# A change to a kernel

A Trainium2 kernel in Tile. Each change is traced through the code before it is run; then its result is given, and at the end why.

## The inputs

From the reference program:

~~~python
kernel_name = 'mk_gnn_preln_d1_gnn_r8_1a2732'
def setup_inputs(seed: int=0):
    np.random.seed(seed)
    _w = jnp.asarray
    def _rec_inputs():
        import jax
        import jax.numpy as jnp
        _gk = jax.random.key(seed)
        x = -0.0001394 + 0.9999 * jax.random.normal(jax.random.fold_in(_gk, 1), (6250, 768), jnp.float32)
        src = jax.random.randint(jax.random.fold_in(_gk, 2), (100000,), 0, 6250, jnp.int32)
        dst = jax.random.randint(jax.random.fold_in(_gk, 3), (100000,), 0, 6250, jnp.int32)
        _o = jnp.argsort(dst, stable=True)
        src = src[_o]
        dst = dst[_o]
        return (x, src, dst)
    x, src, dst = _rec_inputs()
    def _L0_gnn_setup():
        import jax, jax.numpy as jnp
        import numpy as np
        N = 6250
        E = 200000
        IN_DIM = 768
        HID = 256
        OUT_DIM = 768
        HEADS = 4
        NEG_SLOPE = 0.2
        def gat_conv(x, src, dst, W, a_src, a_dst, bias, heads):
            n = x.shape[0]
            h = (x @ W).reshape(n, heads, -1)
            alpha_s = (h * a_src[None]).sum(-1)
            alpha_d = (h * a_dst[None]).sum(-1)
            e = jax.nn.leaky_relu(alpha_s[src] + alpha_d[dst], NEG_SLOPE)
            m = jax.ops.segment_max(e, dst, num_segments=n)
            e = jnp.exp(e - m[dst])
            denom = jax.ops.segment_sum(e, dst, num_segments=n)
            alpha = e / (denom[dst] + 1e-16)
            out = jax.ops.segment_sum(h[src] * alpha[:, :, None], dst, num_segments=n)
            return out.reshape(n, -1) + bias
        key = jax.random.key(seed)
        ks = jax.random.split(key, 12)
        C1 = HID // HEADS
        x = jax.random.normal(ks[0], (N, IN_DIM), dtype=jnp.float32)
        edge_index = jax.random.randint(ks[1], (2, E), 0, N, dtype=jnp.int64)
        sc = lambda f: 1.0 / np.sqrt(f)
        W1 = jax.random.normal(ks[2], (IN_DIM, HEADS * C1), jnp.float32) * sc(IN_DIM)
        a_src1 = jax.random.normal(ks[3], (HEADS, C1), jnp.float32) * sc(C1)
        a_dst1 = jax.random.normal(ks[4], (HEADS, C1), jnp.float32) * sc(C1)
        b1 = jnp.zeros((HEADS * C1,), jnp.float32)
        W2 = jax.random.normal(ks[5], (HID, HID), jnp.float32) * sc(HID)
        a_src2 = jax.random.normal(ks[6], (1, HID), jnp.float32) * sc(HID)
        a_dst2 = jax.random.normal(ks[7], (1, HID), jnp.float32) * sc(HID)
        b2 = jnp.zeros((HID,), jnp.float32)
        Wm1 = jax.random.normal(ks[8], (HID, HID), jnp.float32) * sc(HID)
        bm1 = jnp.zeros((HID,), jnp.float32)
        Wm2 = jax.random.normal(ks[9], (HID, OUT_DIM), jnp.float32) * sc(HID)
        bm2 = jnp.zeros((OUT_DIM,), jnp.float32)
        return {'x': x, 'edge_index': edge_index, 'W1': W1, 'a_src1': a_src1, 'a_dst1': a_dst1, 'b1': b1, 'W2': W2, 'a_src2': a_src2, 'a_dst2': a_dst2, 'b2': b2, 'Wm1': Wm1, 'bm1': bm1, 'Wm2': Wm2, 'bm2': bm2}
    _L0_gnn_all = _L0_gnn_setup()
    _L0_gnn_in = {k: v for k, v in _L0_gnn_all.items() if k in ('W1', 'a_src1', 'a_dst1', 'b1', 'W2', 'a_src2', 'a_dst2', 'b2', 'Wm1', 'bm1', 'Wm2', 'bm2')}
    del _L0_gnn_all
    return {'x': x, 'src': src, 'dst': dst, 'L0_gnn_W1': _L0_gnn_in['W1'], 'L0_gnn_a_src1': _L0_gnn_in['a_src1'], 'L0_gnn_a_dst1': _L0_gnn_in['a_dst1'], 'L0_gnn_b1': _L0_gnn_in['b1'], 'L0_gnn_W2': _L0_gnn_in['W2'], 'L0_gnn_a_src2': _L0_gnn_in['a_src2'], 'L0_gnn_a_dst2': _L0_gnn_in['a_dst2'], 'L0_gnn_b2': _L0_gnn_in['b2'], 'L0_gnn_Wm1': _L0_gnn_in['Wm1'], 'L0_gnn_bm1': _L0_gnn_in['bm1'], 'L0_gnn_Wm2': _L0_gnn_in['Wm2'], 'L0_gnn_bm2': _L0_gnn_in['bm2']}
~~~

## The kernel

This version passes the check below. Parts that the changes do not touch are left out, as marked.

~~~python
from contextlib import ExitStack
from types import SimpleNamespace
import concourse.bass as bass
import concourse.tile as tile
from concourse import mybir
from concourse.bass import ds
from concourse.masks import make_identity
from concourse._compat import with_exitstack
F32 = mybir.dt.float32
BF16 = mybir.dt.bfloat16
I32 = mybir.dt.int32
AF = mybir.ActivationFunctionType
ALU = mybir.AluOpType
AX = mybir.AxisListType
P = 128
N = 6250
E = 100000
IN_DIM = 768
HID = 256
OUT_DIM = 768
SLOPE = 0.2
EPS = 1e-5
BIG = 1e30
NT = -(-N // P)
NQ = 4 * NT
TPG = 4
NG = NQ
LEAD = 2 * P
EP = NG * TPG * P
NET = NG * TPG
FIRST = LEAD // P
LAST = -(-(LEAD + E) // P)
NU = NG // 2
AHEAD = 10
PAD_DST = 1 << 20
LIMIT = 20.0
TPC = 8
CH = P * TPC
NCH = EP // CH
@with_exitstack
def kernel_body(
    ctx: ExitStack,
    tc: tile.TileContext,
    x: bass.AP,
    xT: bass.AP,
    src_cols: bass.AP,
    dst_cols: bass.AP,
    dst_rows: bass.AP,
    W1: bass.AP,
    W1T: bass.AP,
    A1: bass.AP,
    b1: bass.AP,
    W2: bass.AP,
    W2T: bass.AP,
    A2: bass.AP,
    b2: bass.AP,
    Wm1: bass.AP,
    bm1: bass.AP,
    Wm2: bass.AP,
    bm2: bass.AP,
    out: bass.AP,
):
    nc = tc.nc
    KI = IN_DIM // P
    KH = HID // P
    def pool(name, bufs, **kw):
        return ctx.enter_context(tc.tile_pool(name=name, bufs=bufs, **kw))
    const = pool("const", 1)
    dram = pool("dram", 1, space=bass.MemoryType.DRAM)
    edges_stack = ExitStack()
    ps = edges_stack.enter_context(tc.tile_pool(name="ps", bufs=2, space=bass.MemoryType.PSUM))
    def bcast(src, n, off=0):
        return bass.AP(tensor=src.tensor, offset=src.offset + off, ap=[[0, P], [1, n]])
    ident = const.tile([P, P], F32, name="ident")
    make_identity(nc, ident)
    iota = const.tile([P, P], F32, name="iota")
    nc.gpsimd.iota(iota, pattern=[[1, P]], base=0, channel_multiplier=0,
                   allow_small_or_imprecise_dtypes=True)
    pidx = const.tile([P, 1], F32, name="pidx")
    nc.gpsimd.iota(pidx, pattern=[[0, 1]], base=0, channel_multiplier=1,
                   allow_small_or_imprecise_dtypes=True)
    wbase = const.tile([P, NG, TPG], F32, name="wbase")
    nc.gpsimd.iota(wbase, pattern=[[32, NG], [0, TPG]], base=-64, channel_multiplier=0,
                   allow_small_or_imprecise_dtypes=True)
    iota_ps = ps.tile([P, P], F32, name="iota_ps", bufs=1)
    nc.vector.tensor_copy(iota_ps, iota)
    eps_c = const.tile([P, 1], F32, name="eps_c")
    nc.vector.memset(eps_c, EPS)
    ones_c = const.tile([P, 1], F32, name="ones_c")
    nc.vector.memset(ones_c, 1.0)
    keep = const.tile([P, 4], F32, name="keep")
# ... lines 92 to 94 left out
    src_i = const.tile([P, NET], I32, name="src_i")
    dst_f = const.tile([P, NET], F32, name="dst_f")
    dcol = const.tile([P, NET], F32, name="dcol")
    dmod_d = dram.tile([NCH, CH], BF16, name="dmod_d")
    flags = const.tile([P, 4], F32, name="flags")
    heads = {1: 4, 2: 1}
    RW = {1: 4 * (HID // 4 + 1), 2: HID + 2}
    TW = {1: RW[1] + 4, 2: RW[2]}
    table, sd = {}, {}
    for layer, H in heads.items():
        table[layer] = dram.tile([NT * P, TW[layer]], F32, name=f"table{layer}")
        sd[layer] = const.tile([P, NT, 2 * H], F32, name=f"sd{layer}")
    def with_scores(ps, wp, W, WT, A, K, H, name):
        loaded = weights_in(wp, WT, A, K, H, name)
        w = wp.tile([P, K, HID + 2 * H], F32, name=name)
        nc.sync.dma_start(w[:, :, :HID], W.rearrange("(k p) f -> p k f", p=P))
        scores_in(ps, w, *loaded, K, H)
        return w
    def weights_in(wp, WT, A, K, H, name):
        a = wp.tile([P, KH, 2 * H], F32, name=f"{name}a")
        nc.scalar.dma_start(a, A.rearrange("(j p) h -> p j h", p=P))
        wt = wp.tile([P, KH, K * P], F32, name=f"{name}T")
        nc.sync.dma_start(wt, WT.rearrange("(j p) f -> p j f", p=P))
        return wt, a
    def scores_in(ps, w, wt, a, K, H):
        p = ps.tile([P, K, 2 * H], F32, name="aps", tag="e")
        for k in range(K):
            for j in range(KH):
                nc.tensor.matmul(p[:, k], wt[:, j, k * P:(k + 1) * P], a[:, j],
                                 start=(j == 0), stop=(j == KH - 1))
        nc.vector.tensor_copy(w[:, :, HID:], p)
    def runs(n):
        return [(a, b) for a, b in ((0, n // 16 * 16), (n // 16 * 16, n)) if a < b]
    def load_x(xp, i):
        n = min(P, N - i * P)
        t = xp.tile([P, IN_DIM], F32, name="xt", tag="xt")
        if n < P:
            nc.vector.memset(t, 0.0)
        for a, b in runs(n):
            nc.sync.dma_start(t[a:b], x[i * P + a:i * P + b])
        return t, n
    def heads_row(row):
        return row[:, :RW[1]].rearrange("p (h c) -> p h c", h=4)
    def edge_places(ones):
        dst_i = ones.tile([P, NET], I32, name="dst_i")
        dri = ones.tile([NCH, CH], I32, name="dri")
        for to, of in ((dst_i, dst_cols), (dri, dst_rows), (src_i, src_cols)):
            nc.sync.dma_start(to, of)
            yield
            yield
        for layer in bT:
            with nc.allow_non_contiguous_dma(reason="256 numbers"):
                nc.sync.dma_start(bT[layer], {1: b1, 2: b2}[layer].rearrange("(k p) -> p k", p=P))
            yield
        drm = ones.tile([NCH, CH], BF16, name="drm")
        for d, n, w, to, f in ((dst_i, P, NET, dcol, dst_f), (dri, NCH, CH, drm, None)):
            m = ones.tile([n, w], I32, name=f"m{n}")
            nc.vector.tensor_scalar(m, d, P - 1, None, ALU.bitwise_and)
            yield
            if f is None:
                f = ones.tile([n, w], F32, name=f"f{n}")
            nc.vector.tensor_copy(f, d)
            yield
            far = ones.tile([n, w], F32, name=f"far{n}")
            nc.vector.tensor_scalar(far, f, float(N), 256.0, ALU.is_ge, ALU.mult)
            yield
            nc.vector.tensor_add(to, far, m)
            yield
        nc.sync.dma_start(dmod_d, drm)
    bT = {layer: const.tile([P, KH], F32, name=f"bT{layer}") for layer in (1, 2)}
    gp = edges_stack.enter_context(tc.tile_pool(name="gathered", bufs=AHEAD + 2))
    rowsp = edges_stack.enter_context(tc.tile_pool(name="rows", bufs=3))
    maskp = edges_stack.enter_context(tc.tile_pool(name="masks", bufs=5))
    mask_d = dram.tile([NU * P, 8 * P], BF16, name="mask_d")
    edges_stack.enter_context(tc.manual_schedule())
    with tc.tile_pool(name="w1p", bufs=1) as wp, tc.tile_pool(name="x1", bufs=6) as xp, \
            tc.tile_pool(name="wk1", bufs=3) as wk, tc.tile_pool(name="once", bufs=1) as ones:
        xs, xTs, means, cents, rs = {}, {}, {}, {}, {}
        def fetch_x(i):
            xs[i], _ = load_x(xp, i)
        def fetch_xT(i):
            xTs[i] = xp.tile([P, KI, P], F32, name="xTt")
            nc.sync.dma_start(xTs[i], xT[i].rearrange("p (k n) -> p k n", k=KI))
        def moments(i):
            xt = xs.pop(i)
            stats = wk.tile([P, 2, nc.vector.BN_STATS_DIM], F32, name="stats")
            for j in range(2):
                nc.vector.bn_stats(stats[:, j], xt[:, j * 384:(j + 1) * 384])
            mv = wk.tile([P, 2], F32, name="mv")
            nc.vector.bn_aggr(mv, stats)
            std = wk.tile([P, 1], F32, name="std")
            nc.scalar.activation(std, mv[:, 1:2], AF.Sqrt, bias=eps_c)
            rstd = wk.tile([P, 1], F32, name="rstd", bufs=4)
            means[i] = mv, std, rstd
        def spread_means(i):
            mv, _, rstd = means[i]
            m_ps = ps.tile([P, P], F32, name="mean_ps", tag="n")
            nc.tensor.matmul(m_ps, mv[:, 0:1].to_broadcast([P, P]), ident, start=True, stop=True)
            means[i] = m_ps, rstd
        def centre(i):
            m_ps, rstd = means.pop(i)
            c = wk.tile([P, KI, P], F32, name="cent")
            nc.vector.tensor_sub(c, xTs.pop(i), m_ps.unsqueeze(1).to_broadcast([P, KI, P]))
            r = wk.tile([P, KI, P], F32, name="r")
            nc.scalar.activation(r, c, AF.Relu)
            rs[i] = r, rstd
        def features1(i):
            r, rstd = rs.pop(i)
            h_ps = ps.tile([P, HID + 8], F32, name="h_ps", tag="o", bufs=3)
            for k in range(KI):
                nc.tensor.matmul(h_ps, r[:, k], w1[:, k], start=(k == 0), stop=(k == KI - 1))
            return h_ps, rstd
        def keep1(i, h_ps, rstd):
            row = wk.tile([P, TW[1]], F32, name="row")
            nc.gpsimd.memset(heads_row(row)[:, :, HID // 4:], 1.0)
            nc.scalar.activation(heads_row(row)[:, :, :HID // 4],
                                 h_ps[:, :HID].rearrange("p (h c) -> p h c", h=4), AF.Copy,
                                 scale=rstd)
            nc.scalar.activation(sd[1][:, i], h_ps[:, HID:], AF.Copy, scale=rstd)
            nc.gpsimd.tensor_copy(row[:, RW[1]:], sd[1][:, i, :4])
            nc.sync.dma_start(table[1][i * P:(i + 1) * P], row)
        fetch_x(0)
        loaded = weights_in(wp, W1T, A1, KI, 4, "w1")
        fetch_xT(0)
        w1 = wp.tile([P, KI, HID + 8], F32, name="w1")
        nc.sync.dma_start(w1[:, :, :HID], W1.rearrange("(k p) f -> p k f", p=P))
        for i in range(1, 5):
            fetch_x(i)
            fetch_xT(i)
        pieces = edge_places(ones)
        for i in range(-3, NT):
            if i == 0:
                scores_in(ps, w1, *loaded, KI, 4)
            if 0 <= i:
                if i + 5 < NT:
                    fetch_x(i + 5)
                    fetch_xT(i + 5)
                h = features1(i)
            if i + 3 < NT:
                moments(i + 3)
            if 0 <= i + 2 < NT:
                _, std, rstd = means[i + 2]
                nc.vector.reciprocal(rstd, std)
                spread_means(i + 2)
            if 0 <= i + 1 < NT:
                centre(i + 1)
            if 0 <= i:
                keep1(i, *h)
                if i >= 1:
                    next(pieces, None)
    def prepare(wk, layer, H):
        s, d = sd[layer][:, :, :H], sd[layer][:, :, H:]
        rho = wk.tile([P, NT, H], F32, name="rho")
        nc.scalar.activation(rho, d, AF.Exp, scale=SLOPE - 1.0)
        parts = wk.tile([P, NT, H, 3], BF16, name="parts")
        nc.vector.tensor_copy(parts[:, :, :, 0], rho)
        r1 = wk.tile([P, NT, H], F32, name="r1")
        nc.vector.tensor_sub(r1, rho, parts[:, :, :, 0])
        nc.vector.tensor_copy(parts[:, :, :, 1], r1)
        r2 = wk.tile([P, NT, H], F32, name="r2")
        nc.vector.tensor_sub(r2, r1, parts[:, :, :, 1])
        nc.vector.tensor_copy(parts[:, :, :, 2], r2)
        win = wk.tile([P, NG + 4, 3 * H], BF16, name="win")
        pv = parts.rearrange("p n h k -> p n (h k)").unsqueeze(2)
        for q in range(4):
            r = slice(32 * q, 32 * q + 32)
            to = win[r, q:q + NG].rearrange("p (n j) k -> p n j k", j=4)
            of = pv[r].to_broadcast([32, NT, 4, 3 * H])
            if q % 2:
                nc.scalar.activation(to, of, AF.Copy)
            else:
                nc.vector.tensor_copy(to, of)
        nc.vector.memset(win[64:96, 0:2], 0.0)
        nc.vector.memset(win[96:128, 0:3], 0.0)
        nc.vector.memset(win[0:32, NG:NG + 4], 0.0)
        e1 = wk.tile([P, NT, H], F32, name="e1")
        nc.scalar.activation(e1, s, AF.Exp)
        e2 = wk.tile([P, NT, H], F32, name="e2")
        nc.scalar.activation(e2, s, AF.Exp, scale=SLOPE)
        v = wk.tile([P, NT, H], F32, name="v")
        nc.vector.tensor_mul(v, e2, rho)
        own = wk.tile([P, NT, H], F32, name="own")
        nc.vector.tensor_max(own, v, e1)
        nc.vector.tensor_reduce(flags[:, layer - 1:layer], sd[layer].rearrange("p n k -> p (n k)"),
                                AX.X, ALU.max, apply_absolute_value=True)
        return SimpleNamespace(win=win, own=own)
    drow, mask = {}, {}
    def fetch_rows(r):
        if r < NET // 16:
            drow[r] = rowsp.tile([P, 16 * P], BF16, name="drow")
            nc.sync.dma_start(drow[r], bcast(dmod_d, 16 * P, r * 16 * P))
    def fetch_mask(u):
        if u < NU:
            mask[u] = maskp.tile([P, 8 * P], BF16, name="mask")
            nc.sync.dma_start(mask[u], mask_d[u * P:(u + 1) * P])
    def layer_edges(layer, H, node, pre, matched):
        C = HID // H
        with tc.tile_pool(name=f"eg{layer}", bufs=2) as eg, \
                tc.tile_pool(name=f"hw{layer}", bufs=4) as hwp, \
                tc.tile_pool(name=f"sum{layer}", bufs=4) as sums, \
                tc.tile_pool(name=f"sm{layer}", bufs=4) as sm:
            G, hot, e_ps, o_ps = {}, {}, {}, {}
            def tiles(g):
                return range(max(TPG * g, FIRST) - TPG * g, min(TPG * g + TPG, LAST) - TPG * g)
            def gather(g):
                if not 0 <= g < NG:
                    return
                G[g] = gp.tile([P, TPG, max(TW.values())], F32, name="G")[:, :, :TW[layer]]
                for t in tiles(g):
                    k = TPG * g + t
                    nc.gpsimd.indirect_dma_start(
                        out=G[g][:, t], out_offset=None, in_=table[layer],
                        in_offset=bass.IndirectOffsetOnAxis(ap=src_i[:, k:k + 1], axis=0))
            def both(u):
                return tiles(2 * u)[0], TPG + tiles(2 * u + 1)[-1] + 1
            def make_mask(u):
                if not 0 <= u < NU:
                    return
                if layer == 2:
                    return fetch_mask(u + 1)
                a, b = (t * P for t in both(u))
                mask[u] = maskp.tile([P, 8 * P], BF16, name="mask")
                if u == 0:
                    nc.vector.memset(mask[u][:, :a], 0.0)
                at = u % 2 * 8 * P
                nc.vector.tensor_scalar(mask[u][:, a:b], drow[u // 2][:, at + a:at + b], pidx, None,
                                        ALU.is_equal)
                nc.sync.dma_start(mask_d[u * P:(u + 1) * P], mask[u])
            def make_hot(g):
                if layer == 2 or not 0 <= g < NG:
                    return
                T = tiles(g)
                k, n = TPG * g + T[0], len(T)
                hot[g] = eg.tile([P, TPG, P], F32, name="hot", bufs=3)
                nc.vector.tensor_tensor(
                    hot[g][:, T[0]:T[0] + n], iota_ps.unsqueeze(1).to_broadcast([P, n, P]),
                    dcol[:, k:k + n].unsqueeze(2).to_broadcast([P, n, P]), ALU.is_equal)
            def meet(u):
                if not 0 <= u < NU:
                    return
                e_ps[u] = ps.tile([P, 8, 6 * H], F32, name="e_ps", tag="e")
                m = mask.pop(u)
                for t in range(*both(u)):
                    nc.tensor.matmul(e_ps[u][:, t, :3 * H], m[:, t * P:(t + 1) * P],
                                     pre.win[:, 2 * u + t // TPG + 1], start=True, stop=True)
            def join(u):
                if not 0 <= u < NU:
                    return
                T = slice(*both(u))
                nc.vector.tensor_reduce(
                    e_ps[u][:, T, 3 * H:4 * H],
                    e_ps[u][:, T, :3 * H].rearrange("p t (h k) -> p t h k", k=3), AX.X, ALU.add)
            def pair(g, p):
                if 2 * p not in tiles(g):
                    return
                T = slice(2 * p, 2 * p + 2)
                sc = G[g][:, T, RW[1]:] if layer == 1 else G[g][:, T, HID:HID + 1]
                e1 = sm.tile([P, 2, H], F32, name="e1")
                nc.scalar.activation(e1, sc, AF.Exp)
                e2 = sm.tile([P, 2, H], F32, name="e2")
                nc.scalar.activation(e2, sc, AF.Exp, scale=SLOPE)
                at = TPG * (g % 2) + 2 * p
                rho, v, w = (e_ps[g // 2][:, at:at + 2, k * H:(k + 1) * H] for k in range(3, 6))
                nc.vector.tensor_mul(v, e2, rho)
                if layer == 2:
                    w = sm.tile([P, 2, H], F32, name="w")
                    nc.vector.tensor_max(w, v, e1)
                    hw = hwp.tile([P, 2, P], F32, name="hw")
                    for t in range(2):
                        k = TPG * g + 2 * p + t
                        nc.vector.tensor_scalar(hw[:, t], iota_ps, dcol[:, k:k + 1], w[:, t],
                                                ALU.is_equal, ALU.mult)
                else:
                    nc.vector.tensor_max(w, v, e1)
                    hw = hwp.tile([P, 2, H, C + 1], F32, name="hw")
                    nc.vector.tensor_mul(
                        hw, G[g][:, T, :RW[1]].rearrange("p t (h c) -> p t h c", h=H),
                        w.unsqueeze(3).to_broadcast([P, 2, H, C + 1]))
                if g not in o_ps:
                    o_ps[g] = ps.tile([P, RW[layer]], F32, name="o_ps", tag="o", bufs=3)
                for t in range(2):
                    k = 2 * p + t
                    if layer == 2:
                        l, r = hw[:, t], G[g][:, k]
                    else:
                        l, r = hot[g][:, k], hw[:, t].rearrange("p h c -> p (h c)")
                    nc.tensor.matmul(o_ps[g], l, r[:, :RW[layer]], start=(k == tiles(g)[0]),
                                     stop=(k == TPG - 1))
            done, run, late = {}, {}, []
            def gather_up(g):
                if not 0 <= g < NG:
                    return
                acc = sums.tile([P, RW[layer]], F32, name="acc")
                last = g == NG - 1
                if g == 0:
                    nc.vector.tensor_copy(acc, o_ps.pop(g))
                else:
                    k = (g + 1) % 4
                    nc.vector.scalar_tensor_tensor(acc, run[0], ones_c if last else keep[:, k:k + 1],
                                                   o_ps.pop(g), ALU.mult, ALU.add)
                run[0] = acc
# ... lines 396 to 398 left out
                elif 0 <= t < NT - 1:
                    if q == 0:
                        done[t] = sums.tile([P, RW[layer]], F32, name="sum", bufs=3)
# ... lines 402 to 405 left out
            def advance():
                for step in list(late):
                    if next(step, 0) == 0:
                        late.remove(step)
# ... lines 410 to 420 left out
            for g in range(NG):
# ... lines 422 to 426 left out
                if odd:
                    join(u + 1)
                else:
                    if g % 4 == 0:
                        if layer == 1:
                            fetch_rows(g // 4 + 3)
                        node.prefetch(g // 4)
                    else:
                        node.ahead(g // 4)
                    meet(u + 1)
# ... lines 437 to 440 left out
                G.pop(g)
                hot.pop(g, None)
                if layer == 1 and g == NG - 3:
                    for k in range(3):
# ... lines 445 to 448 left out
    def turn(o):
        p = ps.tile([P, KH, P], F32, name="tp", tag="n")
        for j in range(KH):
            nc.tensor.transpose(p[:, j], o[:, j * P:(j + 1) * P], ident)
        return p
    def straighten(wk, layer, p):
        rT = wk.tile([P, KH, P], F32, name="rT")
        for j in range(KH):
            nc.scalar.activation(rT[:, j], p[:, j], AF.Relu, bias=bT[layer][:, j:j + 1])
        return rT
    with tc.tile_pool(name="w2p", bufs=1) as wp, tc.tile_pool(name="wk2", bufs=2) as wk:
        w2 = []
        class Node1:
            rows, mine = {}, {}
            def prefetch(self, t):
                self.rows[t] = wk.tile([P, RW[1]], F32, name="row1", bufs=3)
                nc.sync.dma_start(self.rows[t], table[1][t * P:(t + 1) * P, :RW[1]])
            def ahead(self, t):
                C = HID // 4
                self.mine[t] = wk.tile([P, 4, C + 1], F32, name="mine")
                nc.vector.tensor_mul(self.mine[t], heads_row(self.rows.pop(t)),
                                     pre1.own[:, t].unsqueeze(2).to_broadcast([P, 4, C + 1]))
            def steps(self, t, sum_):
                C = HID // 4
                all_ = wk.tile([P, 4, C + 1], F32, name="all_")
                nc.vector.tensor_add(all_, self.mine.pop(t), sum_.rearrange("p (h c) -> p h c", h=4))
                rden = wk.tile([P, 4], F32, name="rden")
                nc.vector.reciprocal(rden, all_[:, :, C])
                o = wk.tile([P, HID], F32, name="o")
                nc.vector.tensor_mul(o.rearrange("p (h c) -> p h c", h=4), all_[:, :, :C],
                                     rden.unsqueeze(2).to_broadcast([P, 4, C]))
                p = turn(o)
                yield 1
                rT = straighten(wk, 1, p)
                h_ps = ps.tile([P, HID + 2], F32, name="h_ps", tag="n")
                for k in range(KH):
                    nc.tensor.matmul(h_ps, rT[:, k], w2[0][:, k], start=(k == 0), stop=(k == KH - 1))
                yield 1
                row = wk.tile([P, TW[2]], F32, name="row2")
                nc.scalar.activation(row[:, :HID + 1], h_ps[:, :HID + 1], AF.Copy)
# ... lines 489 to 491 left out
        with tc.tile_pool(name="pre1", bufs=1) as pre:
            pre1 = prepare(pre, 1, 4)
            layer_edges(1, 4, Node1(), pre1,
                        lambda: w2.append(with_scores(ps, wp, W2, W2T, A2, KH, 1, "w2")))
    with tc.tile_pool(name="wmp", bufs=1) as wp, tc.tile_pool(name="x3", bufs=3) as xp, \
            tc.tile_pool(name="wk3", bufs=2) as wk, tc.tile_pool(name="pre2", bufs=1) as pre:
        wm1 = wp.tile([P, KH, HID], F32, name="wm1")
        wm2 = wp.tile([P, KH, OUT_DIM], F32, name="wm2")
        bm1c = wp.tile([P, KH], F32, name="bm1c")
        bm2r = wp.tile([1, OUT_DIM], F32, name="bm2r")
        ones_r = wp.tile([1, P], F32, name="ones_r")
        half = OUT_DIM // 2
        pre2 = SimpleNamespace()
        bad_i = const.tile([1, 1], I32, name="bad_i")
        def matched():
            vars(pre2).update(vars(prepare(pre, 2, 1)))
            nc.scalar.dma_start(wm1, Wm1.rearrange("(k p) f -> p k f", p=P))
            nc.scalar.dma_start(wm2, Wm2.rearrange("(k p) f -> p k f", p=P))
            with nc.allow_non_contiguous_dma(reason="256 numbers"):
                nc.scalar.dma_start(bm1c, bm1.rearrange("(k p) -> p k", p=P))
            nc.scalar.dma_start(bm2r, bass.AP(tensor=bm2.tensor, offset=bm2.offset,
                                              ap=[[0, 1], [1, OUT_DIM]]))
            nc.vector.memset(ones_r, 1.0)
        def hold(ok):
            bad = ok.tile([P, 4], F32, name="bad")
            rel = ok.tile([P, NET], F32, name="rel")
            nc.vector.tensor_sub(rel, dst_f, wbase.rearrange("p g t -> p (g t)"))
            nc.vector.tensor_reduce(flags[:, 2:3], rel, AX.X, ALU.min)
            far = ok.tile([P, NET], F32, name="far")
            nc.vector.tensor_scalar(far, dst_f, float(N), -float(PAD_DST), ALU.is_ge, ALU.mult)
            rel2 = ok.tile([P, NET], F32, name="rel2")
            nc.vector.tensor_add(rel2, rel, far)
            nc.vector.tensor_reduce(flags[:, 3:4], rel2, AX.X, ALU.max)
            nc.vector.tensor_scalar(bad[:, 0:2], flags[:, 0:2], LIMIT, None, ALU.is_gt)
            nc.vector.tensor_scalar(bad[:, 2:3], flags[:, 2:3], 0.0, None, ALU.is_lt)
            nc.vector.tensor_scalar(bad[:, 3:4], flags[:, 3:4], float(P), None, ALU.is_ge)
            n_ps = ps.tile([1, 4], F32, name="n_ps", tag="n")
            nc.tensor.matmul(n_ps, ones_c, bad, start=True, stop=True)
            n_sb = ok.tile([1, 1], F32, name="n_sb")
            nc.vector.tensor_reduce(n_sb, n_ps, AX.X, ALU.add)
            nc.vector.tensor_scalar(bad_i, n_sb, 1.0, None, ALU.min)
        class Node2:
            rows, xs = {}, {}
            def prefetch(self, t):
                self.rows[t] = wk.tile([P, RW[2]], F32, name="row3", bufs=3)
                nc.sync.dma_start(self.rows[t], table[2][t * P:(t + 1) * P])
                n = min(P, N - t * P)
                self.xs[t] = xp.tile([P, IN_DIM], F32, name="xt", tag="xt"), n
                for a, b in runs(n):
                    nc.sync.dma_start(self.xs[t][0][a:b], x[t * P + a:t * P + b])
                if t == 3:
                    with tc.tile_pool(name="ok", bufs=1) as ok:
                        hold(ok)
                if t == 6:
                    pre2.is_bad = nc.values_load(bad_i, min_val=0, max_val=1)
            def ahead(self, t):
                pass
            def steps(self, t, sum_):
                xt, n = self.xs.pop(t)
                all_ = wk.tile([P, RW[2]], F32, name="all_")
                nc.vector.scalar_tensor_tensor(all_, self.rows.pop(t), pre2.own[:, t], sum_,
                                               ALU.mult, ALU.add)
                rden = wk.tile([P, 1], F32, name="rden")
                nc.vector.reciprocal(rden, all_[:, HID + 1:])
                yield 1
                o = wk.tile([P, HID], F32, name="o")
                nc.scalar.activation(o, all_[:, :HID], AF.Copy, scale=rden)
                p = turn(o)
                yield 1
                rT = straighten(wk, 2, p)
                m_ps = ps.tile([P, KH, P], F32, name="m_ps", tag="n")
                for j in range(KH):
                    for k in range(KH):
                        nc.tensor.matmul(m_ps[:, j], wm1[:, k, j * P:(j + 1) * P], rT[:, k],
                                         start=(k == 0), stop=(k == KH - 1))
                yield 1
                mT = wk.tile([P, KH, P], F32, name="mT")
                for j in range(KH):
                    nc.scalar.activation(mT[:, j], m_ps[:, j], AF.Relu, bias=bm1c[:, j:j + 1])
                y = wk.tile([P, 2, half], F32, name="y")
                y_ps = [None, None]
                for s in range(2):
                    y_ps[s] = ps.tile([P, half], F32, name="y_ps", tag="n")
                    nc.tensor.matmul(y_ps[s], ones_r, bm2r[:, s * half:(s + 1) * half],
                                     start=True, stop=False)
                    for j in range(KH):
                        nc.tensor.matmul(y_ps[s], mT[:, j], wm2[:, j, s * half:(s + 1) * half],
                                         start=False, stop=(j == KH - 1))
                    yield 1
                for s in range(2):
                    nc.vector.tensor_add(y[:n, s], y_ps[s][:n], xt[:n, s * half:(s + 1) * half])
# ... lines 583 to 589 left out
    edges_stack.close()
    with tc.If(pre2.is_bad):
        general(ctx, tc, locals())
def general(ctx, tc, v):
    nc = tc.nc
    KH = HID // P
    const, dram, bcast, ident, sd, table = (
        v[k] for k in ("const", "dram", "bcast", "ident", "sd", "table"))
    NTP = NT + 1
    RWG = 4 * (HID // 4 + 1)
    with ExitStack() as own:
        def pool(name, bufs, **kw):
            return own.enter_context(tc.tile_pool(name=name, bufs=bufs, **kw))
        keepp = pool("gen", 1)
        sm = pool("gsm", 1)
        wk = pool("gwk", 1)
        ps = pool("gps", 2, space=bass.MemoryType.PSUM)
        gdram = pool("gdram", 1, space=bass.MemoryType.DRAM)
        pidx = keepp.tile([P, 2], F32, name="gpidx")
        nc.gpsimd.iota(pidx, pattern=[[P, 2]], base=0, channel_multiplier=1,
                       allow_small_or_imprecise_dtypes=True)
        iota2 = keepp.tile([P, 2 * P], F32, name="giota2")
        nc.gpsimd.iota(iota2, pattern=[[1, 2 * P]], base=0, channel_multiplier=0,
                       allow_small_or_imprecise_dtypes=True)
        first = keepp.tile([P, NTP], F32, name="gfirst")
        nc.gpsimd.iota(first, pattern=[[P, NTP]], base=0, channel_multiplier=0,
                       allow_small_or_imprecise_dtypes=True)
        dstf_d = gdram.tile([NCH, CH], F32, name="dstf_d")
        ends = keepp.tile([P, 2], F32, name="ends")
        with tc.tile_pool(name="gonce", bufs=1) as ones:
            dri = ones.tile([NCH, CH], I32, name="gdri")
            nc.sync.dma_start(dri, v["dst_rows"])
            drf = ones.tile([NCH, CH], F32, name="gdrf")
# ... lines 623 to 625 left out
            far = ones.tile([NCH, CH], F32, name="gfar")
            nc.vector.tensor_scalar(far, drf, float(N), -float(PAD_DST), ALU.is_ge, ALU.mult)
            real = ones.tile([NCH, CH], F32, name="greal")
            nc.vector.tensor_add(real, drf, far)
            nc.vector.tensor_reduce(ends[:NCH, 1:2], real, AX.X, ALU.max)
        ends_i = keepp.tile([P, 2], I32, name="ends_i")
        nc.vector.tensor_copy(ends_i[:NCH], ends[:NCH])
        ends_t = keepp.tile([P, 2], I32, name="ends_t")
        nc.vector.tensor_scalar(ends_t[:NCH], ends_i[:NCH], 7, None, ALU.arith_shift_right)
        lohi_d = gdram.tile([NCH, 2], I32, name="lohi_d")
        nc.sync.dma_start(lohi_d, ends_t[:NCH])
        lohi = keepp.tile([1, NCH, 2], I32, name="lohi")
        nc.sync.dma_start(lohi, bass.AP(tensor=lohi_d.tensor, offset=lohi_d.offset,
                                        ap=[[0, 1], [2, NCH], [1, 2]]))
        acc = keepp.tile([P, NTP, RWG], F32, name="gacc")
        nc.gpsimd.memset(acc[:, NT], 0.0)
        st = keepp.tile([P, NTP, 2, 4], F32, name="gst")
        nc.gpsimd.memset(st[:, NT], 0.0)
        def keep_nodes(layer, H, i):
            C = HID // H
            if layer == 1:
                nc.sync.dma_start(acc[:, i], table[1][i * P:(i + 1) * P, :RWG])
            else:
                nc.sync.dma_start(acc[:, i, :HID], table[2][i * P:(i + 1) * P, :HID])
                nc.vector.memset(acc[:, i, HID:HID + 1], 1.0)
            nc.vector.tensor_copy(st[:, i, :, :H], sd[layer][:, i].rearrange("p (k h) -> p k h", k=2))
        def chunk(layer, H, c, b):
            C = HID // H
            idx = sm.tile([P, TPC], I32, name="idx")
            nc.sync.dma_start(idx, v["src_cols"][:, ds(c * TPC, TPC)])
            di = sm.tile([P, TPC], I32, name="di")
            nc.sync.dma_start(di, v["dst_cols"][:, ds(c * TPC, TPC)])
            df = sm.tile([P, TPC], F32, name="df")
            nc.vector.tensor_copy(df, di)
            TWl = v["TW"][layer]
            G = wk.tile([P, TPC, TWl], F32, name="G", tag="G")
            for t in range(TPC):
                nc.gpsimd.indirect_dma_start(
                    out=G[:, t], out_offset=None, in_=table[layer],
                    in_offset=bass.IndirectOffsetOnAxis(ap=idx[:, t:t + 1], axis=0))
            sc = G[:, :, RWG:] if layer == 1 else G[:, :, HID:HID + 1]
            s_in = sm.tile([P, H, TPC], F32, name="s_in")
            nc.scalar.activation(s_in, sc.rearrange("p t h -> p h t"), AF.Copy)
            s_ps = ps.tile([P, P], F32, name="s_ps", tag="tp")
            nc.tensor.transpose(s_ps[:H * TPC], s_in.rearrange("p h t -> p (h t)"), ident)
            s_sb = sm.tile([H * TPC, P], F32, name="s_sb")
            nc.scalar.activation(s_sb, s_ps[:H * TPC], AF.Copy)
            s_d = gdram.tile([H * TPC, P], F32, name="s_d", tag=f"s_d{layer}")
            nc.sync.dma_start(s_d, s_sb)
            drow = wk.tile([P, CH], F32, name="drow", tag="drow")
            nc.scalar.dma_start(drow, bcast(dstf_d[ds(c, 1)], CH))
            base = sm.tile([P, 1], F32, name="base")
            nc.vector.tensor_copy(base, first[:, ds(b, 1)])
            nid = sm.tile([P, 2], F32, name="nid")
            nc.vector.tensor_scalar(nid, pidx, base, None, ALU.add)
            drel = sm.tile([P, TPC], F32, name="drel")
            nc.vector.tensor_scalar(drel, df, base, None, ALU.subtract)
            mask = wk.tile([P, 2, CH], F32, name="mask", tag="mask")
            pen = wk.tile([P, 2, CH], BF16, name="pen", tag="pen")
            for w in range(2):
                nc.vector.tensor_scalar(mask[:, w], drow, nid[:, w:w + 1], None, ALU.is_equal)
                nc.vector.tensor_scalar(pen[:, w], drow, nid[:, w:w + 1], -BIG, ALU.not_equal, ALU.mult)
            hot = wk.tile([P, TPC, 2 * P], F32, name="hot", tag="hot")
            for t in range(TPC):
                nc.vector.tensor_scalar(hot[:, t], iota2, drel[:, t:t + 1], None, ALU.is_equal)
            top = sm.tile([P, 2, H], F32, name="top")
            junk = wk.tile([P, CH], F32, name="junk", tag="junk")
            for h in range(H):
                S = wk.tile([P, CH], F32, name="S", tag="S")
# ... lines 695 to 699 left out
            was = sm.tile([P, 2, 2, H], F32, name="was")
            nc.vector.tensor_copy(was, st[:, ds(b, 2), :, :H])
            new = sm.tile([P, 2, H], F32, name="new")
            nc.vector.tensor_max(new, was[:, :, 0], top)
            both = sm.tile([P, 2, 2, H], F32, name="both")
            nc.vector.tensor_add(both[:, :, 0], was[:, :, 0], was[:, :, 1])
            nc.vector.tensor_add(both[:, :, 1], new, was[:, :, 1])
            m = sm.tile([P, 2, 3, H], F32, name="m")
# ... lines 708 to 712 left out
            fall = sm.tile([P, 2, H], F32, name="fall")
            nc.vector.tensor_sub(fall, m[:, :, 0], m[:, :, 1])
            fade = sm.tile([P, 2, H], F32, name="fade")
            nc.scalar.activation(fade, fall, AF.Exp)
            e_ps = ps.tile([P, TPC, 2, H], F32, name="e_ps", tag="mm")
# ... lines 718 to 721 left out
            z = sm.tile([P, TPC, H], F32, name="z")
            nc.vector.tensor_add(z, sc, e_ps[:, :, 1])
            l = sm.tile([P, TPC, H], F32, name="l")
            nc.vector.scalar_tensor_tensor(l, z, SLOPE, z, ALU.mult, ALU.max)
            d = sm.tile([P, TPC, H], F32, name="d")
            nc.vector.tensor_sub(d, l, e_ps[:, :, 0])
            dn = sm.tile([P, TPC, H], F32, name="dn")
            nc.vector.tensor_scalar(dn, d, 0.0, None, ALU.min)
            wt = sm.tile([P, TPC, H], F32, name="wt")
            nc.scalar.activation(wt, dn, AF.Exp)
            hw = wk.tile([P, TPC, H, C + 1], F32, name="hw", tag="hw")
# ... lines 733 to 738 left out
            kept = wk.tile([P, 2, RWG], F32, name="kept", tag="kept")
# ... lines 740 to 743 left out
            for w in range(2):
                o_ps = ps.tile([P, RWG], F32, name="o_ps", tag="o")
# ... lines 746 to 751 left out
        def edges(layer, H):
            with tc.For_i(0, NCH) as c:
                lo = nc.values_load(lohi[:, ds(c, 1), 0], min_val=0, max_val=NT - 1)
                hi = nc.values_load(lohi[:, ds(c, 1), 1], min_val=0, max_val=NT - 1)
                with tc.For_i(lo, hi + 1, 2) as b_any:
                    chunk(layer, H, c, nc.s_assert_within(b_any, 0, NT - 1))
        def turned(layer, H, i):
            C = HID // H
            av = acc[:, i, :H * (C + 1)].rearrange("p (h c) -> p h c", h=H)
            den = sm.tile([P, H], F32, name="den")
            nc.vector.tensor_scalar(den, av[:, :, C], 1e-16, None, ALU.add)
            rden = sm.tile([P, H], F32, name="rden")
            nc.vector.reciprocal(rden, den)
            o = wk.tile([P, HID], F32, name="o")
            nc.vector.tensor_mul(o.rearrange("p (h c) -> p h c", h=H), av[:, :, :C],
                                 rden.unsqueeze(2).to_broadcast([P, H, C]))
            p = ps.tile([P, KH, P], F32, name="tp", tag="tp")
            for j in range(KH):
                nc.tensor.transpose(p[:, j], o[:, j * P:(j + 1) * P], ident)
            rT = wk.tile([P, KH, P], F32, name="rT")
# ... lines 772 to 778 left out
        for i in range(NT):
            rT = turned(1, 4, i)
            h_ps = ps.tile([P, HID + 2], F32, name="h_ps", tag="mm")
            for k in range(KH):
                nc.tensor.matmul(h_ps, rT[:, k], w2[:, k], start=(k == 0), stop=(k == KH - 1))
            row = wk.tile([P, v["TW"][2]], F32, name="row2")
# ... lines 785 to 791 left out
        wm1 = keepp.tile([P, KH, HID], F32, name="gwm1")
        nc.sync.dma_start(wm1, v["Wm1"].rearrange("(k p) f -> p k f", p=P))
        wm2 = keepp.tile([P, KH, OUT_DIM], F32, name="gwm2")
        nc.sync.dma_start(wm2, v["Wm2"].rearrange("(k p) f -> p k f", p=P))
        bm1c = keepp.tile([P, KH], F32, name="gbm1c")
        with nc.allow_non_contiguous_dma(reason="256 numbers"):
            nc.sync.dma_start(bm1c, v["bm1"].rearrange("(k p) -> p k", p=P))
        bm2b = keepp.tile([P, OUT_DIM], F32, name="gbm2b")
        nc.sync.dma_start(bm2b, bcast(v["bm2"], OUT_DIM))
        half = OUT_DIM // 2
        for i in range(NT):
# ... lines 803 to 805 left out
            m_ps = ps.tile([P, KH, P], F32, name="m_ps", tag="mm")
# ... lines 807 to 810 left out
            mT = wk.tile([P, KH, P], F32, name="mT")
            for j in range(KH):
                nc.scalar.activation(mT[:, j], m_ps[:, j], AF.Relu, bias=bm1c[:, j:j + 1])
            y = wk.tile([P, 2, half], F32, name="y")
            for s in range(2):
                y_ps = ps.tile([P, half], F32, name="y_ps", tag="e")
# ... lines 817 to 821 left out
def kernel(**inputs):
# ... lines 823 to 829 left out
    def by_head(*vectors):
        H, C = vectors[0].shape
        a = np.zeros((H * C, len(vectors) * H), np.float32)
        for k, vec in enumerate(vectors):
            for h in range(H):
                a[h * C:(h + 1) * C, k * H + h] = vec[h]
        return a
# ... lines 837 to 852 left out
    args = [nc.dram_tensor(name, a.shape, mybir.dt.from_np(a.dtype), kind="ExternalInput").ap()
            for name, a in arrays.items()]
    args.append(nc.dram_tensor("out_0", (N, OUT_DIM), F32, kind="ExternalOutput").ap())
# ... lines 856 to 860 left out
~~~

## The check

Each version is built for the chip and then run in the instruction-level simulator with its race detector on. The run must end, and the outputs must be finite and agree with the reference within bounds. A version can fail by a data race, a semaphore race, a deadlock, NaN or inf, wrong values, a read of memory that it has not written, or a refusal by the build. The simulator fills memory that was never written with NaN and refuses most reads of bytes that still belong to an earlier tile. Tile gives a tile its slot at its first write; tiles of one tag take their slots in the order in which the code first writes them, while other ready work may be reordered; a deadlock over slots is found when the kernel is built.

## Change 1, to the kernel above

~~~diff
--- before.py
+++ after.py
@@ -325,7 +325,7 @@
                     return
                 T = tiles(g)
                 k, n = TPG * g + T[0], len(T)
-                hot[g] = eg.tile([P, TPG, P], F32, name="hot", bufs=3)
+                hot[g] = eg.tile([P, TPG, P], BF16, name="hot", bufs=3)
                 nc.vector.tensor_tensor(
                     hot[g][:, T[0]:T[0] + n], iota_ps.unsqueeze(1).to_broadcast([P, n, P]),
                     dcol[:, k:k + n].unsqueeze(2).to_broadcast([P, n, P]), ALU.is_equal)
~~~

### Trace

1. The diff has one hunk, in `make_hot`. The tile `hot[g]` of pool `eg1`, default tag, `bufs=3`, shape [128, 4, 128], goes from F32 to BF16. No PSUM tile, semaphore, index, loop or DMA line is edited. Its writer is the `tensor_tensor` with `ALU.is_equal`; its reader is the matmul in `pair` that takes `l, r = hot[g][:, k], hw[:, t]...`.

2. Space. One slot falls from 4*128*4 = 2048 bytes to 1024 bytes per partition, and three slots from 6144 to 3072. Nothing grows.

3. Is the write legal and exact? The inputs are `iota_ps` (PSUM, F32) and `dcol` (SBUF, F32), the output is SBUF. Only one tensor input comes from PSUM, which VectorE permits. The narrower-write limits concern PSUM destinations, and this destination is SBUF. The comparison uses the F32 inputs: columns 0..127 against `dcol`, which is 0..127, plus 256 for padding. Only the result, 0.0 or 1.0, is rounded to bf16, and both are exact. No value is lost here.

4. Coverage. `NT` = 49, `NG` = 196, `NET` = 784, `FIRST` = 2, `LAST` = ceil(100256/128) = 784. For g = 0, `tiles(0)` is 2..3, so k = 2, n = 2, and columns 2 and 3 of `hot[0]` are written. `pair(0, 0)` returns because 0 is not in `tiles(0)`; `pair(0, 1)` reads 2 and 3. For g = 98 all four are written and read. For g = 195 `tiles` is range(0, 4), again all four. No unwritten bytes are read.

5. Slots. Groups 0, 1, 2 take the three slots and group 3 reuses the slot of group 0 after the two matmuls of `pair(0, 1)`. The rotation does not depend on dtype, and tracked accesses to the tile order the reuse. Part of the main loop is left out, but no line of it is in the hunk.

6. Does any other code use `hot` with an assumed dtype? In layer 2 `make_hot` returns at once and `pair` uses `hw[:, t]`, F32, as stationary operand. `general` allocates its own `hot` in `gwk`, F32. So only layer 1's matmul sees the change.

7. That matmul is `nc.tensor.matmul(o_ps[g], l, r[:, :RW[layer]], ...)`. Its first occurrence is g = 0, p = 1, t = 0. The stationary operand `l` is `hot[0][:, 2]`, [128, 128], now BF16. The moving operand comes from `hw = hwp.tile([P, 2, H, C + 1], F32, name="hw")`, so `r` is [128, 260] F32. The output is [128, 260] F32, 1040 bytes, inside one bank.

8. Can one matmul take a BF16 stationary and an F32 moving operand? Every other printed matmul keeps the pair alike: for example, `m` with `pre.win` is BF16 with BF16; `w1` with `r`, `rT` with `w2[0]`, `mT` with `wm2`, `ones_r` with `bm2r`, and layer 2's `hw` with `G` are F32 with F32. The builder describes separate weight loading as unavailable to fp32, where the matmul loads the weights itself, so fp32 is a different path of the instruction from bf16. The Trainium skill's TensorE page also separates fp32 weights from the rest, since fast weight load excludes FP32. A mixed pair falls between the two paths: the weights would need the bf16 load while the stream needs the fp32 treatment.

9. The Trainium skill does not state a rule for mixed operands outright. The split of `rho` into three BF16 `parts` in `prepare`, so that it can meet a BF16 `mask`, fits a requirement that an fp32 operand be matched by fp32. No cast of `hw` stands between its `tensor_mul` and the matmul, so the mixed pair really reaches the builder.

10. If the pair were accepted, the one-hot values would be exact and the sums would be those of before, so wrong values are not the rival; passing is.

11. Weighing: races, slots, coverage and space close in steps 2 to 5. The one exposed place is the BF16 by F32 matmul of layer 1, met while the kernel is being built, before anything is simulated. The forecast is a refusal by the build over operand dtypes, with some chance left that mixing is permitted.

Verdict before the run: the build refuses it (chance of passing: 9 in 100).

### Result

The version was refused by the build.

~~~text
AssertionError: matmul: lhsT has dtype dt.bfloat16 and rhs dt.float32; when either input is float32 or float32r both must have the same dtype (the compiler back end fails NEFF generation with NCC_IBIR034 "Mixing of 32-bit and non-32-bit Matmult inputs not supported"); tensor_copy one operand into a tile of the other's dtype
  line 857, in kernel: kernel_body(tc, *args)
  line 494, in kernel_body: layer_edges(1, 4, Node1(), pre1,
  line 438, in layer_edges: pair(g, 1)
  line 381, in pair: nc.tensor.matmul(o_ps[g], l, r[:, :RW[layer]], start=(k == tiles(g)[0]),
~~~

## Trying a fix

Step 8 found it: in `pair(g, 1)`, lhsT bfloat16 is `hot[g][:, k]` and rhs float32 is `hw`. The repair must supply equal dtypes; widening the stored 0/1 values is exact, whereas rounding `hw` is not. No other printed matmul mixes them.

~~~diff
--- before.py
+++ after.py
@@ -367,4 +367,6 @@
                 else:
                     nc.vector.tensor_max(w, v, e1)
+                    wide = eg.tile([P, 2, P], F32, name="wide")
+                    nc.vector.tensor_copy(wide, hot[g][:, T])
                     hw = hwp.tile([P, 2, H, C + 1], F32, name="hw")
                     nc.vector.tensor_mul(
@@ -378,5 +380,5 @@
                         l, r = hw[:, t], G[g][:, k]
                     else:
-                        l, r = hot[g][:, k], hw[:, t].rearrange("p h c -> p (h c)")
+                        l, r = wide[:, t], hw[:, t].rearrange("p h c -> p (h c)")
                     nc.tensor.matmul(o_ps[g], l, r[:, :RW[layer]], start=(k == tiles(g)[0]),
                                      stop=(k == TPG - 1))
~~~

Both operands are now F32, and 0.0 and 1.0 widen exactly, so the sums are unchanged. The copy covers columns `T`, which `make_hot` writes, also for g = 0. Two `wide` slots take 2048 bytes; with 3072 for `hot` that is below the former 6144. Each slot waits only for earlier matmuls. The remaining risk is the new slot wait under the manual schedule, and it looks small. Chance of passing: 93 in 100.

The patched version passed the check.

The run confirms that the build accepts two F32 operands, and that the outputs agree with the reference within the check's bounds; it was not run on a chip. The patch cures the fault: the program now widens `hot` before the matmul. It keeps the BF16 `hot` tile, but gives up BF16 as the stationary operand and adds one copy per pair and the `wide` slots.

## Why change 1 failed

The deciding rule comes from the message of the build: a matmul with a float32 or float32r input needs both inputs of one dtype. Before the change layer 1 kept it, because `hot` and `hw` were both F32. The rule goes by dtype and not by value, so exact 0.0 and 1.0 in `hot` gave no exemption.

On a chip. The build refuses this version, so no program exists and nothing reaches a chip.

The trace in hindsight. The forecast was right, by the real cause. Steps 7 and 8 decided it: the first followed both operands into one matmul, the second asked whether such a pair is legal. The recount agrees: `LAST` = ceil(100256/128) = 784, the moving width is 4*65 = 260, and three slots fall from 6144 to 3072 bytes.

Steps 8 and 9 rested on inference from the fp32 weight path and from the `rho` split. The message supplies the rule and settles the doubt that steps 10 and 11 left open. Steps 3 to 5, on exact one-hot values, coverage and slots, were not run in the refused version. The patched version keeps the BF16 `hot` tile and passed, which agrees with them.

To carry over. When the dtype of a tile that feeds a matmul is changed, follow it to each matmul that reads it and compare it with the other operand's dtype: if either is float32 or float32r, both must be the same. Exactly representable values such as 0 and 1 do not lift that rule.
